# A change to a kernel

A Trainium2 kernel in raw Bass. Each change is traced through the code before it is run; then its result is given, and at the end why.

## The inputs

From the reference program:

~~~python
kernel_name = 'mk_gnn_preln_d2_gnn_r8_f81a59'
~~~

The reference program's inputs, by name, type and shape:

~~~text
x: float32 [6250, 256]
src: int32 [100000]
dst: int32 [100000]
edge_attr_256: float32 [100000, 256]
L0_gnn_u: float32 [64, 256]
L0_gnn_Wq: float32 [256, 256]
L0_gnn_bq: float32 [256]
L0_gnn_Wk: float32 [256, 256]
L0_gnn_bk: float32 [256]
L0_gnn_Wv: float32 [256, 256]
L0_gnn_bv: float32 [256]
L0_gnn_Wo: float32 [256, 256]
L0_gnn_bo: float32 [256]
L0_gnn_W1: float32 [256, 768]
L0_gnn_b1: float32 [256]
L0_gnn_W2: float32 [256, 256]
L0_gnn_b2: float32 [256]
L1_gnn_W1: float32 [256, 256]
L1_gnn_b1: float32 [256]
L1_gnn_Wn: float32 [512, 256]
L1_gnn_bn: float32 [256]
L1_gnn_w_param: float32 [256]
L1_gnn_b_param: float32 [256]
~~~

## The kernel

This version passes the check below. Parts that the changes do not touch are left out, as marked.

~~~python
import itertools
from contextlib import ExitStack
import concourse.bass as bass
from concourse import mybir
F32, F16 = mybir.dt.float32, mybir.dt.float16
I32, I16 = mybir.dt.int32, mybir.dt.int16
ALU = mybir.AluOpType
ACT = mybir.ActivationFunctionType
AX = mybir.AxisListType.X
P = 128
N, E, D = 6250, 100000, 256
HEADS = 8
# ... lines 13 to 19 left out
NWS = -(-N // SW)
GROUPS = 5
SPREAD = 1
G1 = GROUPS - SPREAD
SORTS = G1 + GROUPS
EG = E // GROUPS
KP = 125
COLS = EG // KP
TILES = -(-EG // P)
TAILS = NWS - 1
JT = TILES + TAILS
JW = -(-JT // 4) * 4
LOADS = 8
NLOC = 160
BOTH = NLOC + TILES
TREST = TILES - P
TURN = 512 - P
RING = 64
SLOTS, TB = 5, 4
BEATS = -(-TILES // TB)
OHS = 12
QUAD = 4
SEGS = 7
WSEG = NWS // SEGS
BATCH = 4
BATCHES = COLS // BATCH
COLUMN_OPS = 4
COUNT_ATOM = SEGS
CC_ATOM = COUNT_ATOM + 3
PLACE_ATOM = CC_ATOM + 5
PRE_ATOM = PLACE_ATOM + 13
PW = 3
PRES = -(-NWS // PW)
TREE_ATOM = PRE_ATOM + PRES
SPLIT_ATOM = TREE_ATOM + 8
RANK_ATOMS = SPLIT_ATOM + 4
FINAL_ATOM = RANK_ATOMS + BATCHES * COLUMN_OPS + 5
TURN_ATOM = FINAL_ATOM + 5
BIAS_ATOM = FINAL_ATOM + 9
# ... lines 59 to 64 stand in the diff
EPS = 1e-5
FMAX = 3.4028234663852886e38
EB = 4
EB = 4
EBLK = EB * P
EBLKS = -(-SPREAD * EG // EBLK)
ELAST = (SPREAD * EG - (EBLKS - 1) * EBLK) // EB
EARLY = 16
ETILES = EB * EBLKS
COPIES = 4
AROWS = NBLK * P
FSLOTS = 4
PIECES = 8
FILLS = (4, 7, 7, 7)
PIECE = AROWS // P * D // PIECES
ESLOTS = 4
MSLOTS = 6
QSLOTS = 3
XLOADS = 16 * CBODIES
FIRST = 13
WBLOCK = 6
CSTEP = (EBLKS - FIRST) // (NW + 2)
KEY0 = 1024
assert NWS % SEGS == 0 and NW % CHB == 0 and COLS % BATCH == 0 and BOTH <= 512 and RING & (RING - 1) == 0 and NWS * SW >= N
assert (SPREAD * EG) % EB == 0 and EBLKS <= P and EARLY % 2 == 0 and ETILES % COPIES == 0 and N + P < AROWS and CSTEP >= 1 and 2 * FIRST >= NW
TAIL = N - (NBLK - 2) * P
VECS = ["bq", "bk", "bv", "bo", "b1", "lb1", "wp", "bp"]
class Chain:
    def __init__(self, eng, sem, base=0):
        self.eng, self.sem, self.base, self.n = eng, sem, base, 0
    def mark(self, ins):
        self.n += 1
        ins.then_inc(self.sem, 1)
    def sync(self):
        self.eng.wait_ge(self.sem, self.base + self.n)
# ... lines 100 to 105 stand in the diff
        def sb(name, shape, dt=F32):
            return ctx.enter_context(nc.sbuf_tensor(name, shape, dt))
        def sem(name):
            return ctx.enter_context(nc.semaphore(name))
        y0_dram = nc.dram_tensor("y0_scratch", (NW, P, CH), F32).ap()
        aggc_dram = [nc.dram_tensor(f"agg_copy{r}", (AROWS, D), F32).ap() for r in range(COPIES)]
        pre_dram = nc.dram_tensor("pre_scratch", (NW, P, CH), F32).ap()
        ht_dram = nc.dram_tensor("ht_scratch", (NW, P, CH), F32).ap()
        brow_dram = nc.dram_tensor("column_starts", (2, NWS * COLS), F16).ap()
        g_dram = nc.dram_tensor("g_table", (NBLK * P, D), F32).ap()
        g_chunks = g_dram.rearrange("(c j p) f -> c p j f", p=P, j=2)
        agg = sb("agg", [P, NW * CH])
        store = sb("store", [P, (NW + 2 * CHB) * CH])
        oh = sb("oh", [P, CHB * CH])
        dist = sb("dist", [P, 2 * CH])
        msk = sb("msk", [P, NWS * COLS], F16)
        cum = sb("cum", [P, NWS * COLS], F16)
        hits = sb("hits", [P, BATCH * P], F16)
        win = sb("win", [P, SORTS * COLS], F16)
        v1 = sb("v1", [P, SORTS * COLS], F16)
        v2 = sb("v2", [P, SORTS * COLS], F16)
        rtab = sb("rtab", [P, COLS], F16)
        ttab = sb("ttab", [P, COLS], F16)
        idx_all = sb("idx_all", [P, 2 * TILES], I32)
        nloc_all = sb("nloc_all", [P, 2 * JT])
# ... lines 131 to 136 stand in the diff
        sbias = sb("sbias", [P, 2, HEADS])
        dec_a = sb("dec_a", [P, 2 * P], I32)
        dec_b = sb("dec_b", [P, 2], I32)
        dec_c = sb("dec_c", [P, COLS], I32)
        place = sb("place", [P, COLS], I32)
        w1bT = sb("w1bT", [P, KD * D])
        w2T = sb("w2T", [P, KD * D])
        lw1 = sb("lw1", [P, KD, D])
        wn = sb("wn", [P, 2 * KD, D])
        b2bc = sb("b2bc", [P, D])
        bnbc = sb("bnbc", [P, D])
        ident = sb("ident", [P, P])
        tri = sb("tri", [P, P])
        ones = sb("ones", [P, P])
        zr = sb("zr", [P, BOTH], F16)
        iota1 = sb("iota1", [P, SW])
        iota2 = sb("iota2", [P, JT, 2], F16)
# ... lines 154 to 157 left out
        toti = sb("toti", [P, NWS], I32)
# ... lines 159 to 193 left out
        tmov = spare[:, 0:2 * BATCH * TILES].rearrange("p (b n) -> p b n", b=2)
        after = RING * D + BATCH * TILES
        jobtile = store[:, after:after + JT]
        pick = store[:, after + JT:after + 3 * JT].rearrange("p (a n) -> p a n", a=2)
        turned = store[:, after + 3 * JT:after + 3 * JT + 2 * P].rearrange("p (a n) -> p a n", a=2)
        node16 = hits[:, 0:TILES]
        node16i = node16.bitcast(I16)
        nodes = hits[:, NLOC:NLOC + 2 * TILES].bitcast(F32)
# ... lines 202 to 212 left out
        keys = msk[:, 0:4 * GROUPS * COLS].bitcast(I32)
        sort_keys = keys[:, SPREAD * COLS:2 * GROUPS * COLS]
        rows0 = msk[:, 4 * GROUPS * COLS:4 * GROUPS * COLS + 2 * G1 * COLS].bitcast(I32)
        part_a = cum[:, 0:2 * SORTS * COLS].bitcast(I32)
# ... lines 217 to 224 left out
        at = [0]
# ... lines 226 to 231 left out
        scol, dcol, skey, seen, firsts = (area(ETILES).rearrange("p (j b) -> p j b", j=EB) for _ in range(5))
        idx1 = area(ETILES).rearrange("p (b j) -> p b j", j=EB).bitcast(I32)
# ... lines 234 to 236 left out
        raw_src, src_rows = area(EBLK).bitcast(I32), area(EBLK)
# ... lines 238 to 242 left out
        def wTk(t, k):
            return t[:, k * D:(k + 1) * D]
        def vec(name, k):
            c = 2 * VECS.index(name) + k
            return vcol[:, c:c + 1]
        s_keys, s_w, s_w3, s_vec = (sem(n) for n in ("s_keys", "s_w", "s_w3", "s_vec"))
        s_gi, s_p = sem("s_gpconst"), sem("s_vprologue")
        s_wt, s_wtc, s_we = sem("s_wt"), sem("s_wtc"), sem("s_we")
        s_attv, s_attp = sem("s_attention_vector"), sem("s_attention_tensor")
        VC, K8, QKC, YC, MC = range(1, 6)
        VT, QK, Y, M = range(1, 5)
        s_sort, s_cnt, s_pre, s_w2, s_offr = (sem(n) for n in ("s_sort", "s_cnt", "s_pre", "s_w2", "s_offr"))
        s_mask, s_cc, s_start, s_startd, s_startl = (sem(n) for n in
                                                     ("s_mask", "s_colcount", "s_colstart", "s_startstore", "s_startload"))
        s_pf, s_pfd = sem("s_prefix"), sem("s_placed")
        s_col, s_colmm, s_scat, s_dec = (sem(n) for n in ("s_col", "s_colmm", "s_scat", "s_dec"))
        s_hit, s_code, s_lag = sem("s_hit"), sem("s_code"), sem("s_lag")
# ... lines 260 to 265 stand in the diff
        s_h, s_tp, s_hT, s_sc, s_scv = (sem(n) for n in ("s_h", "s_tp", "s_hT", "s_sc", "s_scv"))
        s_d, s_e, s_po, s_w9, s_a1, s_pv = (sem(n) for n in ("s_d", "s_e", "s_po", "s_w9", "s_a1", "s_pv"))
        s_z, s_z2 = sem("s_aggzero"), sem("s_aggzero2")
        s_zt, s_src, s_rows, s_srct, s_scol = (sem(n) for n in ("s_zerotile", "s_src", "s_srcrows", "s_srctr", "s_scol"))
        s_zf = [sem(f"s_copyzero{r}") for r in range(COPIES)]
        s_el = [sem(f"s_edges{q}") for q in range(ESLOTS)]
        s_sr, s_same, s_first, s_ix, s_m1, s_mg = (sem(n) for n in
                                                  ("s_srow", "s_same", "s_first", "s_index", "s_sum1", "s_merged"))
        s_sa = [sem(f"s_scatter{r}") for r in range(COPIES)]
        s_fc = s_el
        s_fa, s_ft, s_fe = sem("s_foldadd"), sem("s_foldtr"), sem("s_foldout")
        s_wg, s_wtr = sem("s_weight"), sem("s_weighttr")
        s_xl = [sem(f"s_xl{q}") for q in range(CHB)]
        s_xb, s_p1, s_t1, s_r, s_p2, s_x1, s_bn = (sem(n) for n in
                                                  ("s_xb", "s_p1", "s_t1", "s_r", "s_p2", "s_x1", "s_bn"))
        s_yl = [sem(f"s_yl{q}") for q in range(CHB)]
        s_ys = [sem(f"s_ys{q}") for q in range(CHB)]
# ... lines 283 to 299 left out
            if a < RANK_ATOMS:
                return 0.6 if TREE_ATOM <= a < SPLIT_ATOM else 0.35
            if a < FINAL_ATOM - 5:
                return 0.42
            return 0.3
        WORK = list(itertools.accumulate((job_weight(a) for a in range(ATOMS)), initial=0.0))
        def spread_over(budgets):
            total = list(itertools.accumulate(budgets))
            cuts = [0] + [sum(w <= WORK[-1] * c / total[-1] + 1e-6 for w in WORK) - 1 for c in total]
            return [range(a, b) for a, b in zip(cuts, cuts[1:])]
        HEADED = spread_over([0.95 if t < TAILS else 1.37 for t in range(LAST_STEP)])
        PLAIN = spread_over([1.0] * LAST_STEP)
        BLOCKS = spread_over([1.0] * (WBLOCK + 1) + [2.0] * (FIRST - WBLOCK - 1) + [0.76] * (EBLKS - 2 - FIRST)) + [range(0)] * 2
        HEADED += [range(0)] * (TILES - LAST_STEP)
        PLAIN += [range(0)] * (TILES - LAST_STEP)
        STAGES = (range(0, G1), range(G1, SORTS))
        def steps(stage):
# ... lines 317 to 329 stand in the diff
        NTH = {job: n for n, job in enumerate(ORDER)}
        JOBS1 = G1 * JT
        def atoms_at(stage, g, t):
            if g not in STAGES[stage] or g + 1 >= SORTS:
                return range(0)
            return (PLAIN if g == STAGES[stage][0] else HEADED)[t]
        def beat_of(g, t):
# ... lines 337 to 342 stand in the diff
            stop = next(n for n in range(p + 1, JT + 1) if n in (TILES, JT) or n % LOADS == 0)
            return slice(g % 2 * JW + p, g % 2 * JW + stop)
        def table(g, n, width):
            at = g % 2 * width + n
            return slice(at, at + 1)
        def copy_of(t):
            return t % 2 if t < EARLY else t % COPIES
        def nth_on_copy(t):
            return sum(copy_of(i) == copy_of(t) for i in range(t))
        def loads_before(q):
            return 16 * len(range(q, EBLKS, ESLOTS))
        def rows_of(b):
            return P if b + 1 < EBLKS else ELAST
        def chunk_of(b):
            return (b - FIRST) // CSTEP if b >= FIRST and (b - FIRST) % CSTEP == 0 and (b - FIRST) // CSTEP < NW else None
        def after_chunk(b):
            return chunk_of(b - 1) if b else None
# ... lines 360 to 362 left out
        def _(sp):
# ... lines 364 to 373 left out
            for n, key in enumerate(("src", "dst")):
# ... lines 375 to 378 left out
            for n, name in enumerate(VECS):
# ... lines 380 to 412 left out
            for b in range(EBLKS):
# ... lines 414 to 416 left out
                    if n < NW:
                        x_stat(n)
                if b + ESLOTS < EBLKS:
                    edge_load(b + ESLOTS)
                if b == FIRST - 1:
                    for n in range(CHB):
                        x_norm(n)
                elif chunk_of(b) is not None and chunk_of(b) + CHB < NW:
                    x_norm(chunk_of(b) + CHB)
                if chunk_of(b) is not None and chunk_of(b) >= 2:
                    pre_store(chunk_of(b) - 2)
            for n in range(NW - 2, NW):
                pre_store(n)
            sp.wait_ge(s_z, 1)
            for r in range(COPIES):
                for n in range(sum(FILLS[:r]), sum(FILLS[:r + 1])):
                    sp.dma_start(agg[:, n * CH:(n + 1) * CH].rearrange("p (j f) -> p j f", j=2),
# ... lines 434 to 439 stand in the diff
            def x_chunk(n):
                q = n % CHB
                if n >= CHB:
                    sp.wait_ge(s_x1, n - CHB + 1)
                sp.dma_start(pre[:, n * CH:(n + 1) * CH], pre_dram[n]).then_inc(s_yl[q], 16)
                x_rows(n)
            for n in range(NW):
                x_chunk(n)
            def y0_store(n):
                sp.wait_ge(s_y0, n + 1)
                sp.dma_start(y0_dram[n], agg[:, n * CH:(n + 1) * CH]).then_inc(s_ys[n % CHB], 16)
            def ht_store(n):
                sp.wait_ge(s_ht, n + 1)
                sp.dma_start(ht_dram[n], pre[:, n * CH:(n + 1) * CH]).then_inc(s_hs, 16)
            def g_store(n):
                sp.wait_ge(s_gc, n + 1)
                sp.dma_start(g_chunks[n], slot2k(ring, CHB + n % CHB).rearrange("p (j f) -> p j f", j=2)).then_inc(s_gs[n % CHB], 16)
            for n in range(NW + 3):
                if n < NW:
                    y0_store(n)
                if 1 <= n <= NW:
                    ht_store(n - 1)
                if n >= 3:
# ... lines 463 to 468 stand in the diff
                if n < LASTS:
                    sp.wait_ge(s_fy, n + 1)
                else:
                    sp.wait_ge(s_fy2, n - LASTS + 1)
                at = pre[:, n * CH:(n + 1) * CH].rearrange("p (j f) -> p j f", j=2)
                if n == NW - 1:
                    sp.dma_start(out[N - TAIL:N, :], at[0:TAIL, 0, :]).then_inc(s_fs, 16)
                else:
                    sp.dma_start(out[n * WIN:(n + 1) * WIN, :].rearrange("(j p) f -> p j f", p=P), at).then_inc(s_fs, 16)
            for n in range(NW):
                q = n % CHB
                sp.wait_ge(s_bm, n + 1)
                sp.dma_start(slot2k(ring, CHB + q), ht_dram[n]).then_inc(s_xl[q], 16)
                sp.dma_start(pre[:, n * CH:(n + 1) * CH], y0_dram[n]).then_inc(s_fl[n // CHB], 16)
                if n >= 2 * CHB + 4:
                    result(n - 2 * CHB - 4)
            for n in range(NW - 2 * CHB - 4, NW):
# ... lines 486 to 488 left out
        def _(gp):
            gp.memset(zeros, 0.0).then_inc(s_zt, 1)
            gp.iota(rows0[0:KP, :], pattern=[[0, G1], [1, COLS]], base=0, channel_multiplier=COLS).then_inc(s_gi, 1)
            gp.iota(dec_a[:, :], pattern=[[1, 2 * P]], base=0, channel_multiplier=0).then_inc(s_gi, 1)
            gp.iota(dec_b[:, 0:2], pattern=[[P, 2]], base=0, channel_multiplier=1).then_inc(s_gi, 1)
            gp.memset(ones[:, :], 1.0).then_inc(s_gi, 1)
            gp.memset(zr[:, :], 0.0).then_inc(s_gi, 1)
            gp.wait_ge(s_gi, 5)
            gp.affine_select(out=tri[:, :], in_=ones[:, :], compare_op=ALU.is_gt, fill=0.0, base=0,
                             pattern=[[1, P]], channel_multiplier=-1).then_inc(s_gi, 1)
            gp.affine_select(out=ident[:, :], in_=ones[:, :], compare_op=ALU.is_equal, fill=0.0, base=0,
                             pattern=[[1, P]], channel_multiplier=-1).then_inc(s_gi, 1)
            gp.memset(pick16[:, :], 0.0).then_inc(s_gi, 1)
            gp.wait_ge(s_gi, 8)
            gp.memset(pick16[:, NWS - 1:NWS], 1.0).then_inc(s_gi, 1)
            gp.affine_select(out=tri16[:, :], in_=tri[:, :], compare_op=ALU.is_gt, fill=1.0, base=KP,
                             pattern=[[0, P]], channel_multiplier=-1).then_inc(s_gi, 1)
            for t in range(ETILES):
                b, j, r = t // EB, t % EB, copy_of(t)
                if j == 0:
                    gp.wait_ge(s_ix, b + 1)
                if j % 2 == 0:
                    gp.wait_ge(s_mg, t // 2 + 1)
                if nth_on_copy(t) == 0:
                    gp.wait_ge(s_zf[r], 16)
                else:
                    gp.wait_ge(s_sa[r], 16 * nth_on_copy(t))
                gp.indirect_dma_start(out=aggc_dram[r][:, :], out_offset=bass.IndirectOffsetOnAxis(ap=idx1[:, b, j:j + 1], axis=0),
                                      in_=merged[:, t // 2 % MSLOTS, (t % 2) * D:(t % 2 + 1) * D], in_offset=None,
                                      compute_op=ALU.add).then_inc(s_sa[r], 16)
            for r in range(COPIES):
                gp.wait_ge(s_sa[r], 16 * sum(copy_of(t) == r for t in range(ETILES)))
            gp.sem_inc(s_z, 1)
            gp.wait_ge(s_a1, 2 + NW)
            gp.wait_ge(s_ps, 16 * NW)
            def fold_piece(to, by, n):
                into, off = (aggc_dram[r].rearrange("(p c) f -> p (c f)", p=P)[:, n * PIECE:(n + 1) * PIECE] for r in (to, by))
                gp.dma_start(into, off, accum_op=ALU.add).then_inc(s_fa, 16)
            def gathers(table_dram, g):
                gp.wait_ge(s_dec, g + 1)
                stage = 0 if g < G1 else 1
                for t in range(TILES):
                    at, done = g * TILES + t, 0
                    old_g, old_t = divmod(at - RING, TILES)
                    if at >= RING and old_g in STAGES[stage]:
# ... lines 534 to 540 stand in the diff
                                          in_offset=bass.IndirectOffsetOnAxis(ap=idx_all[:, table(g, t, TILES)], axis=0)
                                          ).then_inc(s_g[beat_of(g, t) % SLOTS], 16)
                    n = t // 8
                    if t % 8 == 7 and g < 2 and n < PIECES:
                        if g and n == 0:
                            gp.wait_ge(s_fa, 16 * PIECES)
                        fold_piece(1, 2 + g, n)
            for g in range(G1):
                gathers(a["edge_attr"], g)
            def clear(n):
                gp.wait_ge(s_ys[n % CHB], 16 * (n // CHB) + 16)
                gp.memset(agg[:, n * CH:(n + 1) * CH], 0.0).then_inc(s_z2, 1)
            for n in range(NW):
                gp.wait_ge(s_h2, n + 1)
                at = agg[:, n * CH:(n + 1) * CH]
                gp.tensor_tensor(at, at, slot2k(ring, n % CHB), ALU.add).then_inc(s_y0, 1)
                if n >= 4:
# ... lines 558 to 560 left out
            for q in range(CHB):
                gp.wait_ge(s_gs[q], 16 * CBODIES)
            gp.wait_ge(s_hs, 16 * NW)
            for g in range(G1, SORTS):
                gathers(g_dram[:, :], g)
            for n in range(LASTS):
                if n % CHB == 0:
                    gp.wait_ge(s_fl[n // CHB], 16 * CHB)
                    gp.wait_ge(s_nr, n // CHB + 1)
                for j in range(2):
                    at = agg[:, n * CH + j * D:n * CH + (j + 1) * D]
                    r = gp.tensor_scalar(at, at, rstd[:, 2 * n + j:2 * n + j + 1], 0.0, ALU.mult, ALU.max)
                r.then_inc(s_o, 1)
                gp.wait_ge(s_o, n + 1)
                at = pre[:, n * CH:(n + 1) * CH]
                gp.tensor_tensor(at, at, agg[:, n * CH:(n + 1) * CH], ALU.add).then_inc(s_fy, 1)
        @block.scalar
        def _(act):
# ... lines 579 to 592 left out
            def weights_ready():
                for n, (dst, src) in enumerate(((w1aT, pt[0]), (w1bT, pt[2]), (w1cT, pt[3]), (w2T, pt[2]), (woT, pt[0]))):
# ... lines 595 to 597 left out
                act.activation(wexp[:, :], vcol[:, 2 * VECS.index("wp"):2 * VECS.index("wp") + 2], ACT.Exp).then_inc(s_we, 1)
# ... lines 599 to 627 left out
            for b in range(EBLKS):
                n, last = chunk_of(b), after_chunk(b)
# ... lines 630 to 637 left out
                if last is not None:
                    act.wait_ge(s_d, last + 1)
                    act.activation(soft[:, 1, last % 2, :], soft[:, 0, last % 2, :], ACT.Exp).then_inc(s_e, 1)
# ... lines 641 to 650 left out
                elif chunk_of(b - CSTEP) == NW - 1:
                    weights_out(NW - 1)
                    pre_out(NW - 1)
            def distances(q):
                for n in range(QUAD * q, min(QUAD * q + QUAD, len(ORDER))):
# ... lines 656 to 660 left out
                    r = act.activation(distv[:, n % (2 * QUAD), :], iota1[:, :], ACT.Abs, bias=nloc_all[:, table(g, p, JT)])
# ... lines 662 to 668 left out
            def stage_onehots(first, last):
                distances(first)
                for q in range(first, last):
                    if q + 1 < last:
# ... lines 673 to 759 left out
        def _(dve):
            def ts(o, i, a1, a2, o0, o1=None):
                return dve.tensor_scalar(o, i, a1, a2, o0, o1) if o1 is not None else dve.tensor_scalar(o, i, a1, a2, o0)
# ... lines 763 to 771 left out
            pc.mark(dve.tensor_copy(iota2[:, :, :], dec_a[:, 0:JT].unsqueeze(2).to_broadcast([P, JT, 2])))
            pc.mark(dve.tensor_copy(iotac[:, :], dec_b[:, 0:2]))
            pc.mark(ts(low[:, :], tri[:, :], -1.0, 1.0, ALU.mult, ALU.add))
            pc.mark(dve.tensor_copy(ident16[:, :], ident[:, :]))
            pc.mark(ts(trash[:, :], dec_b[:, 0:1], float(N), None, ALU.add))
            pc.do(dve.memset(src_rows, float(N + P)))
# ... lines 778 to 782 left out
            dve.sem_inc(s_rows, 1)
            dve.wait_ge(s_srct, 1)
            pc.do(dve.tensor_copy(scol[:, :, :], pS[:, 0:ETILES].rearrange("p (j b) -> p j b", j=EB)))
            pc.mark(ts(dcol[:, :, :], scol[:, :, :], trash[:, :], None, ALU.subtract))
            pc.do(ts(key16[:, :, :], scol[:, :, :], float(KEY0), None, ALU.add))
            pc.do(dve.tensor_copy(skey[:, :, :], key16.bitcast(F16)[:, :, :]))
            dve.sem_inc(s_scol, 1)
            dve.wait_ge(s_keys, 32)
            pc.do(ts(part_a[K, :], sort_keys[K, :], 7, None, ALU.logical_shift_right))
            pc.do(dve.tensor_copy(win[K, :], part_a[K, :]))
            pc.do(ts(v2i[K, :], sort_keys[K, :], float(KEY0), None, ALU.add))
            half = G1 * COLS
            pc.mark(ts(v1i[K, 0:half], rows0[K, :], float(KEY0), None, ALU.add))
            pc.do(ts(v1i[K, half:], keys[K, 0:GROUPS * COLS], float(KEY0), None, ALU.add))
            def weights_ready():
# ... lines 798 to 801 left out
                for n, (w, bias, dst) in enumerate(((wk_raw, "bk", k8), (wv_raw, "bv", v8))):
# ... lines 803 to 805 left out
                    pc.do(dve.tensor_reduce(kv[:, n, :], dot, AX, ALU.add))
                    c = 2 * VECS.index(bias)
                    pc.do(dve.tensor_tensor(kv[:, n, :], kv[:, n, :], vcol[:, c:c + 2], ALU.add))
                    for k in range(KD):
                        pc.mark(ts(dst[:, k, :], maskh[:, k, :], kv[:, n, k:k + 1], None, ALU.mult))
                    pc.sync()
                dve.sem_inc(s_attv, 1)
                dve.wait_ge(s_attp, QK)
                pc.mark(dve.tensor_copy(qk[:, :, :], pR[:, 384:384 + KD * HEADS].rearrange("p (k h) -> p k h", k=KD)))
                for j in range(2):
                    pc.mark(ts(sbias[:, j, :], pR[:, 416:416 + HEADS], float(DH) ** -0.5, None, ALU.mult))
                pc.sync()
                dve.sem_inc(s_attv, 1)
# ... lines 819 to 823 left out
                dve.sem_inc(s_attv, 1)
# ... lines 825 to 828 left out
            def ln_coefs(which):
                me, mo, qe, qo = (st[:, :, c] for c in (1, 4, 2, 5))
                pc.mark(dve.tensor_tensor(mean[:, :], me, mo, ALU.add))
                pc.mark(dve.tensor_tensor(var[:, :], me, mo, ALU.subtract))
                pc.mark(dve.tensor_tensor(nmr[:, :], qe, qo, ALU.add))
                pc.sync()
                pc.mark(dve.tensor_tensor(var[:, :], var[:, :], var[:, :], ALU.mult))
                pc.mark(ts(mean[:, :], mean[:, :], 0.5, None, ALU.mult))
                pc.mark(ts(nmr[:, :], nmr[:, :], 1.0 / D, EPS, ALU.mult, ALU.add))
                pc.sync()
                pc.do(dve.scalar_tensor_tensor(out=var[:, :], in0=var[:, :], scalar=0.25, in1=nmr[:, :],
                                               op0=ALU.mult, op1=ALU.add))
                dve.sem_inc(s_var, 1)
# ... lines 842 to 845 left out
                dve.sem_inc(s_ln, 1)
            m3 = msk[K, :].rearrange("p (w f) -> p w f", w=NWS)
            p3 = cum[K, :].bitcast(I16).rearrange("p (w f) -> p w f", w=NWS)
            def rank_atom(sig, chain, n):
# ... lines 850 to 859 left out
                elif n < CC_ATOM:
                    pass
                elif n == CC_ATOM:
                    dve.wait_ge(s_cc, sig + 1)
                    do(dve.tensor_copy(colcnt, pS[0:NWS, 0:COLS]))
                elif n == CC_ATOM + 1:
                    do(dve.tensor_tensor_scan(colend, colcnt, colcnt, 0.0, ALU.add, ALU.max))
                elif n == CC_ATOM + 2:
                    ts(diag, ident[0:NWS, 0:NWS], colend[:, COLS - 1:COLS], None, ALU.mult).then_inc(s_cnt, 1)
                elif n == CC_ATOM + 3:
                    do(dve.tensor_tensor(colstart, colend, colcnt, ALU.subtract))
                elif n == CC_ATOM + 4:
                    pass
                elif n == PLACE_ATOM:
# ... lines 874 to 876 left out
                elif n == PLACE_ATOM + 1:
                    do(ts(colstart, colstart, startc[0:NWS, :], None, ALU.add))
                    do(dve.tensor_tensor_scan(endr[:, :], totf[:, :], totf[:, :], 0.0, ALU.add, ALU.max))
                elif n == PLACE_ATOM + 2:
                    do(dve.tensor_copy(brow[:, 0:COLS], colstart))
                    do(dve.tensor_tensor(startr[:, :], endr[:, :], totf[:, :], ALU.subtract))
                elif n == PLACE_ATOM + 3:
                    dve.tensor_tensor(brow[:, COLS:], colstart, brow[:, 0:COLS], ALU.subtract).then_inc(s_start, 1)
                    do(dve.tensor_copy(toti[:, :], startr[:, :]))
                elif n == PLACE_ATOM + 4:
                    do(ts(toti[:, :], toti[:, :], 7, None, ALU.logical_shift_right))
                elif n == PLACE_ATOM + 5:
                    do(dve.tensor_tensor(firstj[:, :], toti[:, :], dec_a[:, 0:NWS], ALU.add))
                elif n == PLACE_ATOM + 6:
                    do(dve.tensor_tensor(cmpw[:, :, 0:NWS], iotac[:, :].unsqueeze(2).to_broadcast([P, 2, NWS]),
                                         firstj[:, :].unsqueeze(1).to_broadcast([P, 2, NWS]), ALU.is_ge))
                elif n == PLACE_ATOM + 7:
                    do(dve.tensor_reduce(w2c[:, :], cmpw[:, :, 0:NWS], AX, ALU.add))
                elif n == PLACE_ATOM + 8:
                    ts(w2c[:, :], w2c[:, :], float(SW), float(SW), ALU.mult, ALU.subtract).then_inc(s_w2, 1)
                elif n < PRE_ATOM:
                    pass
                elif n < TREE_ATOM:
# ... lines 900 to 904 left out
                elif n < SPLIT_ATOM:
# ... lines 906 to 909 left out
                    do(dve.tensor_tensor(target, p3[:, to:to + count, :], p3[:, to + by:to + by + count, :], ALU.add))
                elif n == SPLIT_ATOM:
                    do(ts(dec_c[K, :], place[K, :], 7, None, ALU.logical_shift_right))
                    do(ts(place[K, :], place[K, :], P - 1, None, ALU.bitwise_and))
                elif n == SPLIT_ATOM + 1:
                    do(dve.tensor_copy(rtab[K, :], place[K, :]))
                    do(dve.tensor_copy(ttab[K, :], dec_c[K, :]))
                elif n == SPLIT_ATOM + 2:
                    pass
                elif n == SPLIT_ATOM + 3:
                    dve.sem_inc(s_rank, 1)
            first = Chain(dve, s_sort)
            def column_atom(sig, n):
# ... lines 923 to 932 left out
                if op == 0:
                    if at >= 2:
                        dve.wait_ge(s_colmm, at - 1)
                    dve.tensor_tensor(grid(tmov[K, b, :], TILES), numbers(TILES), pairs(ttab, 0)(TILES), ALU.is_equal)
                elif op == 1:
# ... lines 938 to 946 left out
            def final_atom(sig, n):
                w128 = pR[:, 128:128 + JT]
                if n == 0:
                    dve.wait_ge(s_offr, sig + 1)
                    dve.scalar_tensor_tensor(out=jobtile, in0=w128, scalar=-1.0 / SW, in1=dec_a[:, 0:JT],
                                             op0=ALU.mult, op1=ALU.add).then_inc(s_lag, 1)
                    ts(off_all[:, sig % 2 * JW:sig % 2 * JW + JT], pR[0:1, 128:128 + JT], float(D // SW), None, ALU.mult)
                elif n == 1:
                    dve.wait_ge(s_lag, 4 * sig + 1)
                    for k in range(2):
                        r = ts(pick[:, k, :], jobtile, iotac[:, k:k + 1], -1.0, ALU.is_equal, ALU.mult)
                    r.then_inc(s_pick, 1)
                    ts(lagr[:, :], jobtile[0:1, :], float(sig * TILES), None, ALU.add).then_inc(s_lag, 1)
                elif n == 2:
                    dve.wait_ge(s_lag, 4 * sig + 2)
                    ts(lagr[:, :], lagr[:, :], RING - 1, None, ALU.bitwise_and).then_inc(s_lag, 1)
                elif n == 3:
                    dve.wait_ge(s_scat, sig + 1)
                    dve.tensor_copy(code[:, :], pS[:, 0:TILES]).then_inc(s_code, 1)
# ... lines 966 to 971 stand in the diff
                    ts(idx_all[:, sig % 2 * TILES:(sig % 2 + 1) * TILES], codei[:, :], float(base - KEY0), float(base),
                       ALU.add, ALU.max).then_inc(s_dec, 1)
                    dve.wait_ge(s_code, 2 * sig + 2)
                    ts(nodes, node16i, float(KEY0), None, ALU.subtract).then_inc(s_node, 1)
                elif n == BIAS_ATOM - FINAL_ATOM - 1:
                    dve.wait_ge(s_turn, sig + 1)
                    dve.tensor_copy(turned[:, 0, :], pS[:, TURN:TURN + P])
                    dve.tensor_copy(turned[0:TREST, 1, :], pR[0:TREST, TURN:TURN + P]).then_inc(s_node, 1)
                elif n == ATOMS - FINAL_ATOM - 1:
                    dve.wait_ge(s_nl, 2 * sig + 1)
                    dve.wait_ge(s_lag, 4 * sig + 4)
                    dve.tensor_copy(nloc_all[:, sig % 2 * JT:(sig % 2 + 1) * JT], w128).then_inc(s_nl, 1)
                    dve.sem_inc(s_off, 1)
            def sort_atom(sig, a):
                if a < RANK_ATOMS:
                    rank_atom(sig, first, a)
                elif a < RANK_ATOMS + BATCHES * COLUMN_OPS:
                    column_atom(sig, a - RANK_ATOMS)
                elif a >= FINAL_ATOM:
                    final_atom(sig, a - FINAL_ATOM)
            offsets = {}
            def add_job(g, p):
                n = NTH[g, p]
                if g == 0:
                    for r in range(COPIES):
                        if p == 2 * sum(FILLS[:r]):
                            dve.wait_ge(s_zf[r], 16 + 16 * FILLS[r])
                if load_starts(p):
                    _, values = nc.values_load_multi_w_load_instructions(
                        off_all[0:1, load_of(g, p)], [mybir.EngineType.DVE], min_val=0, max_val=(NWS - 1) * D,
                        skip_runtime_bounds_check_because="a count of at most 48 times 256")
                    offsets.update(((g, p + i), v) for i, v in enumerate(values))
                off = offsets.pop((g, p))
                to = agg[:, bass.ds(off, D)]
                if n:
                    dve.wait_ge(s_acc, n)
                dve.tensor_tensor(to, pt[n % TB][:, 0:D], to, ALU.add).wait_op(s_mm, n + 1, "sem-ge").then_inc(s_acc, 1)
            def tiles(stage):
                for g, t in steps(stage):
# ... lines 1011 to 1024 stand in the diff
                    dve.wait_ge(s_m1, 2 * (b - QSLOTS) + 2)
                for j in range(EB):
                    r = dve.scalar_tensor_tensor(out=same[:, b % QSLOTS, j, :], in0=pt[1][:, j * P:(j + 1) * P],
                                                 scalar=skey[:, j, b:b + 1], in1=low[:, :],
                                                 op0=ALU.is_equal, op1=ALU.mult, accum_out=seen[:, j, b:b + 1])
                r.then_inc(s_same, 1)
            def first_rows(b):
                dve.wait_ge(s_same, b + 1)
                dve.scalar_tensor_tensor(out=firsts[:, :, b], in0=seen[:, :, b], scalar=1.5, in1=dcol[:, :, b],
                                         op0=ALU.is_lt, op1=ALU.mult).then_inc(s_first, 1)
            def targets(b):
                dve.wait_ge(s_first, b + 1)
                ts(idx1[:, b, :], firsts[:, :, b], trash[:, :], None, ALU.add).then_inc(s_ix, 1)
            def stats(n):
                dve.wait_ge(s_xl[n % CHB], 16 * (n // CHB) + 16)
                for j in range(2):
                    r = dve.bn_stats(st[:, 2 * n + j, :], slot2k(ring, n % CHB)[:, j * D:(j + 1) * D])
                r.then_inc(s_bn0, 1)
            def scores(n):
                dve.wait_ge(s_sc, n + 1)
                sc, d = soft[:, 2, n % 2, :].rearrange("p (j h) -> p j h", j=2), soft[:, 0, n % 2, :]
                dve.scalar_tensor_tensor(out=sc, in0=pt[0][:, 0:2 * HEADS].rearrange("p (j h) -> p j h", j=2),
                                         scalar=float(DH) ** -0.5, in1=sbias[:, :, :], op0=ALU.mult, op1=ALU.add).then_inc(s_scv, 1)
# ... lines 1048 to 1057 left out
            for b in range(EBLKS):
                n, last = chunk_of(b), after_chunk(b)
                atoms = BLOCKS[b]
                half = len(atoms) // 2
                if b == WBLOCK:
                    weights_ready()
                if last is not None:
                    weights(last)
                for k in atoms[:half]:
# ... lines 1067 to 1073 left out
                for k in atoms[half:]:
# ... lines 1075 to 1083 left out
            def fold_in(n):
                dve.wait_ge(s_fc[n % FSLOTS], loads_before(n % FSLOTS) + 16 * (n // FSLOTS + 1))
                at = agg[:, n * CH:(n + 1) * CH]
                dve.tensor_tensor(at, fold[n % FSLOTS], at, ALU.add).then_inc(s_fi, 1)
            def add_sums(n):
# ... lines 1089 to 1091 left out
                dve.tensor_tensor(pc_, pt[n % 2][:, :], pc_, ALU.add).then_inc(s_t1, 1)
# ... lines 1093 to 1096 left out
            for n in range(NW):
# ... lines 1098 to 1105 left out
                dve.tensor_tensor(x2, x2, b2bc[:, :].unsqueeze(1).to_broadcast([P, 2, D]), ALU.add).then_inc(s_xb, 1)
                dve.wait_ge(s_xb, n + 1)
                dve.wait_ge(s_p2, n + 1)
                dve.tensor_tensor(agg[:, n * CH:(n + 1) * CH], pt[2 + n % 2][:, :], xq, ALU.add).then_inc(s_x1, 1)
# ... lines 1110 to 1118 left out
            def ht_out(n):
                dve.wait_ge(s_p3, n + 1)
                for m in range(KD):
                    r = ts(pre[:, n * CH + m * WIN:n * CH + (m + 1) * WIN], pt[2 + n % 2][:, m * WIN:(m + 1) * WIN], vec("lb1", m), 0.0,
                           ALU.add, ALU.max)
# ... lines 1124 to 1141 left out
            def ratio(n):
# ... lines 1143 to 1145 left out
                ts(slot2k(ring, q), sums_at[q][:, :], 1e-6, 0.9999999, ALU.max, ALU.min).then_inc(s_v4, 1)
            def unsigmoid(n):
# ... lines 1148 to 1151 left out
                for m in range(KD):
                    h = slot2k(ring, q)[:, m * WIN:(m + 1) * WIN]
                    r = ts(h, h, vec("bp", m), rwexp[:, m:m + 1], ALU.subtract, ALU.mult)
                r.then_inc(s_c, 1)
            def bundle(n):
                dve.wait_ge(s_bm, n + CHB + 1)
                bc = bnbc[:, :].unsqueeze(1).to_broadcast([P, 2, D])
                dve.tensor_tensor(agg[:, n * CH:(n + 1) * CH].rearrange("p (j f) -> p j f", j=2),
                                  pt[n % CHB % 2][:, :].rearrange("p (j f) -> p j f", j=2), bc, ALU.add).then_inc(s_bd, 1)
            def scale(n):
# ... lines 1162 to 1166 left out
                ts(rtop[:, at], tops[:, at], 1e-30, None, ALU.max).then_inc(s_top, 1)
                dve.wait_ge(s_top, 2 * n + 2)
                dve.reciprocal(rtop[:, at], rtop[:, at]).then_inc(s_tr, 1)
            def norm_in(i):
                dve.wait_ge(s_sqd, CHB * (i + 1))
                at = slice(i * 2 * CHB, (i + 1) * 2 * CHB)
                ts(var[:, at], ss[:, at], 2.0 ** -100, None, ALU.max).then_inc(s_nv, 1)
            def norm_out(i):
                dve.wait_ge(s_nq, i + 1)
                at = slice(i * 2 * CHB, (i + 1) * 2 * CHB)
                pc.do(ts(mean[:, at], tops[:, at], 1e30, None, ALU.min))
                pc.do(dve.tensor_tensor(var[:, at], var[:, at], mean[:, at], ALU.mult))
                pc.mark(ts(nmr[:, at], var[:, at], FMAX ** 0.5, None, ALU.is_le))
                pc.do(ts(var[:, at], var[:, at], 1e-12, None, ALU.max))
# ... lines 1181 to 1184 left out
            for n in range(NW):
# ... lines 1186 to 1193 left out
                elif n > CHB and n % CHB == 3:
# ... lines 1195 to 1200 left out
            for n in range(LASTS, NW):
                dve.wait_ge(s_o2, n - LASTS + 1)
                at = pre[:, n * CH:(n + 1) * CH]
                dve.tensor_tensor(at, at, agg[:, n * CH:(n + 1) * CH], ALU.add).then_inc(s_fy2, 1)
        @block.tensor
        def _(pe):
            for s, n in ((s_tp, CHB), (s_scv, 1), (s_a1, 2),
                         (s_pv, 2), (s_bm, CHB), (s_bd, 2)):
                pe.sem_inc(s, n)
# ... lines 1210 to 1217 left out
            def weights_ready():
# ... lines 1219 to 1225 left out
                for n, (w, c0, p) in enumerate(((w1_raw, 0, pt[0]), (w1_raw, 2, pt[2]), (w1_raw, 4, pt[3]), (w2_raw, 0, pt[2]),
# ... lines 1227 to 1264 left out
            def prefix(sig, i):
# ... lines 1266 to 1268 left out
                elif i >= 2:
# ... lines 1270 to 1275 left out
            def job_windows(alone):
                for j in range(2):
                    width = min(P, JT - j * P)
# ... lines 1279 to 1281 left out
            def turn_nodes(sig):
                pe.wait_ge(s_node, 2 * sig + 1)
                pe.transpose(pS[:, TURN:TURN + P], nodes[:, 0:P], ident[:, :])
                pe.transpose(pR[0:TREST, TURN:TURN + P], nodes[:, P:TILES], ident[:, :]).then_inc(s_turn, 1)
            def job_biases(sig):
                pe.wait_ge(s_pick, sig + 1)
                pe.wait_ge(s_node, 2 * sig + 2)
                mm(pR[:, 128:128 + JT], turned[:, 0, :], pick[:, 0, :], True, False, True)
                mm(pR[:, 128:128 + JT], turned[0:TREST, 1, :], pick[0:TREST, 1, :], False, False, True)
# ... lines 1291 to 1298 left out
            def columns(sig, batch):
# ... lines 1300 to 1304 left out
                for a in range(BATCH // 2):
                    for i in range(2):
                        mm(pS[:, 0:TILES], column(ohr[K, b, 0, :], a, i), column(tmov[K, b, :], a, i), False, False, True)
                        r = mm(pS[:, NLOC:NLOC + TILES], column(ohr[K, b, 1, :], a, i), column(tmov[K, b, :], a, i), False, False, True)
                r.then_inc(s_colmm, 1)
            def sort_atom(sig, a):
                if 1 <= a <= SEGS:
                    column_counts(sig, a - 1)
                elif a == CC_ATOM + 3:
# ... lines 1314 to 1328 left out
                elif a == BIAS_ATOM:
# ... lines 1330 to 1389 left out
            for b in range(EBLKS):
                n = chunk_of(b)
                atoms = BLOCKS[b]
                half = len(atoms) // 2
# ... lines 1394 to 1402 left out
                elif n is None and chunk_of(b - CSTEP) == NW - 1:
                    weight_transpose(NW - 1)
                for k in atoms[:half]:
# ... lines 1406 to 1411 left out
                    weighted(n - 1)
                elif n is None and chunk_of(b - CSTEP) == NW - 1:
                    weighted(NW - 1)
                if n is not None:
                    score_product(n)
                for k in atoms[half:]:
                    sort_atom(0, k)
            slots = {}
            def sum_job(g, p):
                n = NTH[g, p]
                if load_starts(p):
                    _, values = nc.values_load_multi_w_load_instructions(
                        slot_all[0:1, load_of(g, p)], [mybir.EngineType.PE], min_val=0, max_val=(RING - 1) * D,
                        skip_runtime_bounds_check_because="a number below 64 times 256")
                    slots.update(((g, p + i), v) for i, v in enumerate(values))
                slot = slots.pop((g, p))
                if n >= TB:
# ... lines 1429 to 1441 stand in the diff
                        sort_atom(g + 1, a)
            pe.wait_ge(s_pv, 2 + NW)
            tiles(0)
            def fold_transpose(n):
                pe.wait_ge(s_fi, n + 1)
                if n >= 2:
                    pe.wait_ge(s_fe, n - 1)
                for j in range(2):
                    for k in range(KD):
                        r = pe.transpose((pA, pB)[n % 2][:, k * WIN + j * P:k * WIN + (j + 1) * P],
                                         agg[:, n * CH + j * D + k * P:n * CH + j * D + (k + 1) * P], ident[:, :])
                r.then_inc(s_ft, 1)
            def sums_product(n):
                pe.wait_ge(s_fe, n + 1)
                if n >= 2:
                    pe.wait_ge(s_t1, n - 1)
                for m in range(KD):
# ... lines 1459 to 1563 left out
~~~

## The check

Each version is built for the chip and then run in the instruction-level simulator with its race detector on. The run must end, and the outputs must be finite and agree with the reference within bounds. A version can fail by a data race, a semaphore race, a deadlock, NaN or inf, wrong values, a read of memory that it has not written, or a refusal by the build. The simulator fills memory that was never written with NaN and refuses most reads of bytes that still belong to an earlier tile.

## Change 1, to the kernel above

~~~diff
--- before.py
+++ after.py
@@ -59,6 +59,8 @@
 ATOMS = FINAL_ATOM + 13
 LAG = 5
 LAST_STEP = 146
+LEAD = 48
+NEEDS = -(-(JT - 1) // TB) + 1
 CHB = 5
 CBODIES = NW // CHB
 LASTS = NW - CHB
@@ -100,6 +102,9 @@
     def do(self, ins):
         self.mark(ins)
         self.sync()
+def hold(eng, sem, value):
+    eng.wait_ge(sem, value)
+    eng.nop(nofuse=True)
 def gnn_program(nc, a, out):
     ctx = ExitStack()
     with ctx:
@@ -131,6 +136,7 @@
         off_all = sb("off_all", [1, 2 * JW], I32)
         slot_all = sb("slot_all", [1, 2 * JW], I32)
         lagr = sb("lagr", [1, JT], I32)
+        need_all = sb("need_all", [1, NEEDS], I32)
         code = sb("code", [P, TILES], F16)
         trash = sb("trash", [P, 1])
         soft = sb("soft", [P, 3, 2, 2 * HEADS])
@@ -260,6 +266,7 @@
         s_node, s_pick, s_turn, s_nl = (sem(n) for n in ("s_node", "s_pick", "s_turn", "s_jobbias"))
         s_g = [sem(f"s_rows{b}") for b in range(SLOTS)]
         s_abs, s_oh, s_mm, s_acc = (sem(n) for n in ("s_abs", "s_oh", "s_mm", "s_acc"))
+        s_land, s_need = sem("s_beatlanded"), sem("s_beatsneeded")
         s_rank, s_off = sem("s_rank"), sem("s_offsets")
         s_ps, s_hs, s_fi = sem("s_prestore"), sem("s_htstore"), sem("s_foldin")
         s_var, s_sq, s_ln = sem("s_var"), sem("s_sqrt"), sem("s_lncoef")
@@ -317,13 +324,19 @@
             for g in STAGES[stage]:
                 for t in range(TILES):
                     yield g, t
-            for t in range(TAILS):
-                yield STAGES[stage][-1] + 1, t
+            if STAGES[stage][-1] not in LASTG:
+                for t in range(TAILS):
+                    yield STAGES[stage][-1] + 1, t
+        LASTG = (SORTS - 1,)
+        def quick_jobs(t):
+            return t if t <= LEAD else LEAD + -(-(t - LEAD) * (JT - LEAD) // (TILES - LEAD))
         def jobs_at(stage, g, t):
             jobs = []
             if t < TAILS and g - 1 in STAGES[stage]:
                 jobs.append((g - 1, TILES + t))
-            if g in STAGES[stage]:
+            if g in LASTG:
+                jobs += [(g, p) for p in range(quick_jobs(t), quick_jobs(t + 1))]
+            else:
                 jobs.append((g, t))
             return jobs
         ORDER = [job for stage in range(2) for g, t in steps(stage) for job in jobs_at(stage, g, t)]
@@ -337,6 +350,8 @@
             return g * BEATS + t // TB
         def rows_landed(beat):
             return 16 * sum(TB if b % BEATS < BEATS - 1 else TILES - TB * (BEATS - 1) for b in range(beat % SLOTS, beat + 1, SLOTS))
+        def landed_before(g, t):
+            return LASTG.index(g) * BEATS + t // TB
         def load_starts(p):
             return p == TILES or p % LOADS == 0
         def load_of(g, p):
@@ -434,6 +449,10 @@
                                  aggc_dram[0].rearrange("(c j p) f -> c p j f", p=P, j=2)[n]).then_inc(s_zf[r], 16)
             for sig in range(1, G1 + 1):
                 column_starts(sig)
+            def forward(g):
+                for t in range(0, TILES, TB):
+                    sp.wait_ge(s_g[beat_of(g, t) % SLOTS], rows_landed(beat_of(g, t)))
+                    sp.sem_inc(s_land, 1)
             sp.wait_ge(s_a1, 2 + NW)
             sp.wait_ge(s_mm, JOBS1)
             sp.wait_ge(s_ps, 16 * NW)
@@ -463,6 +482,7 @@
                     g_store(n - 3)
             for sig in range(G1 + 1, SORTS):
                 column_starts(sig)
+            forward(LASTG[0])
             sp.wait_ge(s_mm, len(ORDER))
             sp.wait_ge(s_hs, 16 * NW)
             def result(n):
@@ -534,7 +554,10 @@
                         done = NTH[old_g, old_t + TAILS] + 1
                     old = beat_of(g, t) - SLOTS
                     if t % TB == 0 and old // BEATS in STAGES[stage]:
-                        done = max(done, NTH[old // BEATS, old % BEATS * TB] + 1)
+                        if old // BEATS in LASTG:
+                            gp.wait_ge(s_land, landed_before(old // BEATS, old % BEATS * TB) + 1)
+                        else:
+                            done = max(done, NTH[old // BEATS, old % BEATS * TB] + 1)
                     if done:
                         gp.wait_ge(s_mm, done)
                     gp.indirect_dma_start(out=store[:, at % RING * D:(at % RING + 1) * D], out_offset=None, in_=table_dram,
@@ -966,6 +989,14 @@
                     dve.tensor_copy(node16, pS[:, NLOC:NLOC + TILES]).then_inc(s_code, 1)
                     dve.wait_ge(s_lag, 4 * sig + 3)
                     ts(slot_all[:, sig % 2 * JW:sig % 2 * JW + JT], lagr[:, :], 8, None, ALU.logical_shift_left).then_inc(s_lag, 1)
+                    if sig in LASTG:
+                        last = LASTG.index(sig)
+                        need = need_all[:, last * NEEDS:(last + 1) * NEEDS]
+                        dve.tensor_copy(need, jobtile[0:1, 0:JT:TB]).then_inc(s_need, 1)
+                        dve.wait_ge(s_need, 3 * last + 1)
+                        ts(need, need, TB.bit_length() - 1, None, ALU.logical_shift_right).then_inc(s_need, 1)
+                        dve.wait_ge(s_need, 3 * last + 2)
+                        ts(need, need, float(last * BEATS + 1), None, ALU.add).then_inc(s_need, 1)
                 elif n == 4:
                     dve.wait_ge(s_code, 2 * sig + 1)
                     base = (SPREAD + sig) * EG if sig < G1 else 0
@@ -1011,14 +1042,15 @@
                     if t == 0 and g in STAGES[stage]:
                         dve.wait_ge(s_off, g + 1)
                     jobs, atoms = jobs_at(stage, g, t), atoms_at(stage, g, t)
-                    half = len(atoms) // 2 if len(jobs) == 2 else len(atoms)
+                    half = len(atoms) // 2 if len(jobs) >= 2 else len(atoms)
                     for a in atoms[:half]:
                         sort_atom(g + 1, a)
-                    add_job(*jobs[0])
+                    for job in jobs[:1]:
+                        add_job(*job)
                     for a in atoms[half:]:
                         sort_atom(g + 1, a)
-                    if len(jobs) == 2:
-                        add_job(*jobs[1])
+                    for job in jobs[1:]:
+                        add_job(*job)
             def find_same(b):
                 dve.wait_ge(s_sr, b + 1)
                 if b >= QSLOTS:
@@ -1429,13 +1461,27 @@
                     pe.wait_ge(s_acc, n - TB + 1)
                 mm(pt[n % TB][:, 0:D], ohv[:, n % OHS, :], store[:, bass.ds(slot, D)], True, True
                    ).wait_op(s_oh, n + 1, "sem-ge").then_inc(s_mm, 1)
+            def await_tiles(last, k):
+                at = last * NEEDS + k
+                if k % LOADS == 0:
+                    stop = (last + 1) * NEEDS if k + LOADS > NEEDS else at + LOADS
+                    _, values = nc.values_load_multi_w_load_instructions(
+                        need_all[0:1, at:stop], [mybir.EngineType.PE], min_val=1, max_val=BEATS)
+                    needs.update(((last, k + i), v) for i, v in enumerate(values))
+                hold(pe, s_land, needs.pop((last, k)))
+            needs = {}
             def tiles(stage):
                 for g, t in steps(stage):
                     for g_, p in jobs_at(stage, g, t):
                         if p == 0:
-                            pe.wait_ge(s_off, g + 1)
-                        if p < TILES and p % TB == 0:
-                            beat = beat_of(g, p)
+                            pe.wait_ge(s_off, g_ + 1)
+                            if g_ in LASTG:
+                                pe.wait_ge(s_need, 3 * LASTG.index(g_) + 3)
+                        if g_ in LASTG:
+                            if p % TB == min(p, 1):
+                                await_tiles(LASTG.index(g_), -(-p // TB))
+                        elif p < TILES and p % TB == 0:
+                            beat = beat_of(g_, p)
                             pe.wait_ge(s_g[beat % SLOTS], rows_landed(beat))
                         sum_job(g_, p)
                     for a in atoms_at(stage, g, t):
~~~

### Trace

1. Hunks in order.
- Constants `LEAD = 48` and `NEEDS`, and a helper `hold` (wait, then a nop).
- New SBUF tensor `need_all [1, NEEDS]` I32 and new semaphores `s_land`, `s_need`.
- `steps`, `LASTG`, `quick_jobs` and `jobs_at` reshape the job order, and with it `ORDER` and `NTH`.
- `landed_before`; SP gains `forward(LASTG[0])`, which turns `s_g` landings into `s_land` counts.
- `gathers` swaps an `s_mm` wait for an `s_land` wait when the older beat belongs to `LASTG`.
- DVE `final_atom` n == 3 builds `need` from `jobtile`.
- DVE `tiles` accepts any number of jobs per step.
- PE gains `await_tiles`, and its `tiles` uses `g_` and awaits tiles dynamically.

2. Numbers. EG = 20000, so TILES = 157. The "48 times 256" bound gives NWS = 49 and TAILS = 48, so JT = 205 and JW = 208. BEATS = 40, SORTS = 9, STAGES = (0..3, 4..8), LASTG = (8,). NEEDS = ceil(204/4) + 1 = 52. `jobtile[0:1, 0:JT:TB]` takes indices 0, 4, ..., 204, which is 52 elements and matches. `need_all` costs 208 bytes per partition, a small growth.

3. `need` values. Does each element hold the right beat count? Job p uses tile p minus its window number, from 0 to 204 - 48 = 156. The shift by `TB.bit_length() - 1` = 2 gives 0..39, and adding 1 gives 1..40, inside `min_val=1, max_val=BEATS`. `s_need` reaches 3 after three DVE instructions, with waits at 1 and 2 between them. PE waits for 3 at job (8, 0). All three are VectorE operations on partition 0 in SBUF, so this closes.

4. `await_tiles` indices. The test `p % TB == min(p, 1)` fires at p = 0 (k = 0), p = 1 (k = 1), p = 5 (k = 2), ..., p = 201 (k = 51). Index k covers jobs 4k-3..4k with the tile of job 4k. Loads happen at k = 0, 8, ..., 48, the last one taking 4 entries, 48..51. Each pop has a prior update.

5. `quick_jobs`. For t <= 48 it returns t. At t = 49 it is 48 + ceil(157/109) = 50. At t = 157 it is 48 + 157 = 205. Group 8 therefore gets exactly jobs 0..204 within its 157 steps, and dropping its tail steps loses none. Jobs (7, 157..204) still come in at t < 48 through the first branch of `jobs_at`.

6. Could `forward` stall the gathers of group 8? Before beats 5, 6, ... of group 8, gp waits for `s_land` at least 1, 2, .... SP counts a beat once its `s_g` total is reached, and that needs only earlier gathers. The ring wait for tile t asks for job t - 64 + 48 = t - 16. PE at job 4k-3 asks for tiles up to 4k+3 at most, whose ring wait is for job 4k-13, already finished. No cycle arises inside group 8.

7. `jobs_at` at the end of stage 0. The old second test was `if g in STAGES[stage]`. The new text is `if g in LASTG: ... else: jobs.append((g, t))`. Does something else keep the tail steps from adding a head job? For stage 0, `STAGES[0][-1]` is 3, which is not in (8,), so `steps(0)` yields (4, 0)..(4, 47). In `jobs_at(0, 4, 0)` the first branch adds (3, 157). Then 4 is not in LASTG, so the `else` adds (4, 0). No line filters it. Stage 0 now contains (4, 0)..(4, 47) beside the tails of group 3, and stage 1 contains them again.

8. Effect on `ORDER` and `NTH`. Stage 0 has 4 * 205 + 48 = 868 entries, while `JOBS1 = G1 * JT` stays 820. `NTH` is a dict comprehension over `enumerate(ORDER)`, so the later entry wins and NTH[4, 0] = 868. Before the tail, stage 0 has 3 * 205 + 157 = 772 entries. (3, 157) is entry 772, (4, 0) is entry 773, and (3, 158) is entry 774.

9. PE at the step (4, 0) of `tiles(0)`. After job (3, 157), the pair (4, 0) has p == 0 and waits `s_off` >= 5. `atoms_at(0, 3, t)` runs sort 4 during group 3, so that count can arrive. Then `p < TILES and p % TB == 0` gives beat_of(4, 0) = 160, slot 0, and `pe.wait_ge(s_g[0], rows_landed(160))`. The count includes the four gathers of group 4, tiles 0..3.

10. Can gp issue them? `for g in range(G1): gathers(a["edge_attr"], g)` covers only groups 0..3. Group 4 is issued after `gp.wait_ge(s_h2, n + 1)` for every n, after `s_gs` and after `s_hs`. The `s_gs` increments come from SP's `g_store`, on the far side of the fold and node phases. PE's own part of those, `fold_transpose` and `sums_product`, follows `tiles(0)` in its stream, and PE is parked inside `tiles(0)`. The wait closes a cycle: PE needs the rows, gp needs the later phase, and that phase needs PE.

11. A second, independent block. `sum_job(4, 0)` takes n = 868 and waits `s_acc` >= 865, and DVE `add_job(4, 0)` waits `s_acc` >= 868 and `s_mm` >= 869. By then only 773 jobs have run. The increments between would have to come from instructions behind these waits on the same engines. Neither can pass, whatever the data.

12. Does the build stop earlier with a missing key? `slots` and `offsets` refill at p = 0, 8, ..., 40, and p = 0..47 are popped in both stages, so no KeyError is seen. A race ahead of the stall: DVE skips its `s_off` wait at (4, 0), but `off_all` was written earlier on the same engine, and later DVE increments of `s_lag` and `s_nl` were waited on afterwards. The one-hot limits for stage 0 are in left-out lines and do not remove the PE wait.

13. Forecast. The stall of steps 9 to 11 is certain on every schedule, at the first tail step of stage 0, before any of the new group 8 machinery runs. The remaining pieces (`need_all`, `forward`, `await_tiles`) count correctly. Less certain is how the builder treats the bounds check on the `need_all` load, which lacks the skip argument the other loads carry; the Trainium skill does not say. The expected result is a deadlock.

Verdict before the run: it deadlocks (chance of passing: 3 in 100).

### Result

The version deadlocked.

~~~text
DeadlockException: Deadlock detected!
simulate(): machine quiescent with 24 timeline(s) still parked — deadlock:
  core 0 I-11347: parked on SemWait { wait: SyncWait { sync_type: semaphore, id: 141, ant_name: Some("s_mm"), wait_mode: sem_ge_imm, wait_value: Some(774), wait_reg: None }, receive_overhead_ns: 8 }
  core 0 I-337: parked on SemWait { wait: SyncWait { sync_type: semaphore, id: 141, ant_name: Some("s_mm"), wait_mode: sem_ge_imm, wait_value: Some(820), wait_reg: None }, receive_overhead_ns: 0 }
  core 0 I-4047: parked on SemWait { wait: SyncWait { sync_type: semaphore, id: 221, ant_name: Some("s_h2"), wait_mode: sem_ge_imm, wait_value: Some(1), wait_reg: None }, receive_overhead_ns: 35 }
[cut]
~~~

## Trying a fix

Steps 7 to 10 found it: the bare `else` in `jobs_at` puts group 4 into stage 0. With 773 matmuls possible, `s_mm` >= 774 and `JOBS1` = 820 stay unmet; gp waits `s_h2` >= 1 before group 4's gathers. The rest of the message is cut.

~~~diff
--- before.py
+++ after.py
@@ -337,5 +337,5 @@
             if g in LASTG:
                 jobs += [(g, p) for p in range(quick_jobs(t), quick_jobs(t + 1))]
-            else:
+            elif g in STAGES[stage]:
                 jobs.append((g, t))
             return jobs
~~~

Stage 0 again holds 4 * 205 = 820 jobs and `ORDER` 1845, each once, so its tail asks for no row of group 4. Group 8 keeps its faster order, whose 52 needs and 40 forwarded beats count out. The first run stalled before that part, so the register-held wait, the bounds check on the `need_all` load and the registers in use are untested; those are the remaining risk. Chance of passing: 82 in 100.

The patched version passed the check.

The run confirms that the restored filter cures the stall; the patched version was not run on a chip. The reordered jobs, `forward` and `await_tiles` stay, so nothing of the change is given up. The try's "faster order" is unsupported, since speed was not timed. Its registers were not untested: the first run's message comes from `simulate()`, which follows the build, so the build had already taken the `need_all` load and its registers, and only their behaviour in the run was open. The `need_all` load and the register-held wait passed together with the rest, not in a run of their own. No other printed place shows the same slip.

## Why change 1 failed

The deciding rule comes from the code: a wait must not need increments that can come only after it has passed, also by way of other engines. Before the change, `if g in STAGES[stage]` kept the tail of a stage from starting the next group's own jobs. The engines would wait the same way on a chip, so a run there would hang (not run).

The trace in hindsight. Steps 7 to 10 decided it, and they hold. The printed part of the message shows neither PE's wait on `s_g[0]` nor a wait on `s_acc`; those follow from the code. Step 11's second block, on `s_acc`, follows from the overwritten `NTH`. It goes with the same repair, so the patched version lacks it.

Step 12 left the one-hot limits to omitted lines. Its remark that DVE increments of `s_nl` "were waited on afterwards" has no printed support at that point for sort 4: the printed wait, `s_nl` >= 2 * sig + 1, stands before DVE's own increment of that sort.

The patched version keeps the `need_all` load without the skip argument. That the builder accepts this load, which step 13 doubted, was already shown when the first version reached `simulate()`; the pass shows that the load also runs in the check.

To carry over. When a job generator shared by several engines is rewritten, enumerate its tail steps and compare the stage's total with constants such as `JOBS1`. Check also that a dict built from it has no repeated key.
